# A change to a kernel

A Trainium2 kernel in raw Bass. Each change is traced through the code before it is run; then its result is given, and at the end why.

## The inputs

The reference program's inputs, by name, type and shape:

~~~text
x: float32 [2, 1024, 256]
ctx_1024: float32 [2, 154, 256]
L0_xattn_Wq: float32 [256, 256]
L0_xattn_b_q: float32 [256]
L0_xattn_Wk: float32 [256, 256]
L0_xattn_b_k: float32 [256]
L0_xattn_Wv: float32 [256, 256]
L0_xattn_b_v: float32 [256]
L0_xattn_Wo: float32 [256, 256]
L0_xattn_b_o: float32 [256]
L0_ffn_fast_b: float32 [16, 16]
L0_ffn_w_fc: float32 [1024, 256]
L0_ffn_w_proj: float32 [256, 1024]
L0_ffn_u: float32 [1024, 16]
L0_ffn_v: float32 [16, 256]
L0_ffn_gate: float32 []
L1_xattn_wq_w: float32 [256, 256]
L1_xattn_wk_w: float32 [256, 256]
L1_xattn_wv_w: float32 [256, 256]
L1_xattn_dense_w: float32 [256, 256]
L1_xattn_wq_b: float32 [256]
L1_xattn_wk_b: float32 [256]
L1_xattn_wv_b: float32 [256]
L1_xattn_dense_b: float32 [256]
L1_ffn_w_queries: float32 [256, 256]
L1_ffn_keys: float32 [4, 128, 2, 32]
L1_ffn_down_embed: float32 [4096, 256]
L1_ffn_up_embed: float32 [4096, 256]
L1_ffn_w_gate: float32 [512, 256]
L1_ffn_w_up: float32 [512, 256]
L1_ffn_w_down: float32 [256, 512]
L2_xattn_Wq: float32 [256, 256]
L2_xattn_Wk: float32 [256, 256]
L2_xattn_Wv: float32 [256, 256]
L2_xattn_Wo: float32 [256, 256]
L2_ffn_gate_weight: float32 [8, 256]
L2_ffn_w_gate: float32 [8, 128, 256]
L2_ffn_w_up: float32 [8, 128, 256]
L2_ffn_w_down: float32 [8, 256, 128]
L2_ffn_ws_gate: float32 [256, 256]
L2_ffn_ws_up: float32 [256, 256]
L2_ffn_ws_down: float32 [256, 256]
L3_xattn_Wq: float32 [256, 256]
L3_xattn_bq: float32 [256]
L3_xattn_Wk: float32 [256, 256]
L3_xattn_bk: float32 [256]
L3_xattn_Wv: float32 [256, 256]
L3_xattn_bv: float32 [256]
L3_xattn_Wo: float32 [256, 256]
L3_xattn_bo: float32 [256]
L3_ffn_Wg: float32 [256, 8]
L3_ffn_We: float32 [8, 256, 256]
L3_ffn_be: float32 [8, 256]
~~~

## The kernel

This version passes the check below. Parts that the changes do not touch are left out, as marked.

~~~python
from contextlib import ExitStack
import concourse.bass as bass
import numpy as np
from concourse import mybir
FP, BF, U32 = mybir.dt.float32, mybir.dt.bfloat16, mybir.dt.uint32
ALU, ACT, AX = mybir.AluOpType, mybir.ActivationFunctionType, mybir.AxisListType
P = 128
STOP = None
B, T, D = 2, 1024, 256
S = 154
H, DH = 16, 16
KT = D // P
NCH, CH = 4, 512
TI = CH // P
SR = S - P
SP_ = 160
# ... lines 17 to 19 left out
NKEY, TOPK, PH, NEXP1, INTER = 128, 8, 4, 4096, 512
E2, M2 = 8, 10
E3 = 8
U = SP_ // 16
EXT = T + SP_
TOPC = 6
RING, GRP = 20, 4
NG = PH * TOPK // GRP
Q_PARTS, K_PARTS = (0, 0, 0, 1, 1, 1, 2), (0, 1, 2, 0, 1, 2, 0)
# ... lines 29 to 33 left out
STEPS = dict(kv=(2, 0, 4), attn1=(1, 3, 2, 0, 4, 0, 1), attn2=(0, 2, 3, 0, 2, 1, 1), ffn1=(2, 0, 0, 1, 0, 0, 2),
             ffn2=(2, (1, 1, 1, 0, 1, 1, 1, 1, 1, 0), 0, 4, 2))
# ... lines 36 to 45 left out
def columns(pack):
    at, out = 0, {}
# ... lines 48 to 66 left out
def build(nc, io, stop=None):
# ... lines 68 to 89 left out
    with ctx:
        def sb(name, shape, dt=FP):
            return ctx.enter_context(nc.sbuf_tensor(name, shape, dt))
        def sem(name):
            return ctx.enter_context(nc.semaphore(name))
        x_sb = sb("x_sb", [P, NCH * TI, D])
# ... lines 96 to 107 left out
        KC, KN = columns(CONST_PACK)
# ... lines 109 to 121 left out
        psum = ctx.enter_context(nc.psum_tensor("psum", [P, 8, 512], FP))
        scrq = nc.dram_tensor("scr_queries", (3, D, CH), BF).ap()
        scrk = nc.dram_tensor("scr_keys", (3, D, B * SP_), BF).ap()
        scr1 = nc.dram_tensor("scr_corr", (4, P, T + 16), FP).ap()
        scr2 = nc.dram_tensor("scr_roll", (B, H, 2 * T), FP).ap()
        scrv = nc.dram_tensor("scr_v", (B, SP_, D), FP).ap()
        def bank(i):
            return psum[:, i, :]
        ident = const[:, KC["ident"]]
# ... lines 131 to 135 left out
        def w(name, kt=KT, where=wattn, cols=AC):
            return where[:, cols[name]].rearrange("p (k n) -> p k n", k=kt)
        def keys(b):
            at = b * H * SP_ // 2
            return bufB[:, at:at + H * SP_ // 2].bitcast(BF).rearrange("p (h k) -> p h k", h=H)
        VA_AT = H * SP_
# ... lines 142 to 147 left out
        def vrest(b):
            at = VA_AT + 1024 + b * 512
            return bufB[:, at:at + 512].rearrange("p (g n) -> p g n", g=G4)
        ld_const, ld_x0, ld_x, ld_ctx, ld_rope = (sem(s) for s in ("ld_const", "ld_x0", "ld_x", "ld_ctx", "ld_rope"))
        ld_attn = sem("ld_attn")
        ld_f0, ld_f1, ld_f2, ld_f3 = sem("ld_f0"), sem("ld_f1"), sem("ld_f2"), sem("ld_f3")
        ends = {e: sem(f"end_{e}") for e in ("pe", "act", "dve")}
        ld_late = sem("ld_late")
        fr_var, fr_std, fr_xn, fr_tp, fr_ev = (sem(s) for s in ("fr_var", "fr_std", "fr_xn", "fr_tp", "fr_ev"))
        kv_k, kv_kt, kv_v, kv_z, kv_m, kv_p, kv_wr, kv_rd = (
            sem(s) for s in ("kv_k", "kv_kt", "kv_v", "kv_z", "kv_m", "kv_p", "kv_wr", "kv_rd"))
        sk_q, sk_f, sk_p, sk_wr, sk_rd = (sem(s) for s in ("sk_q", "sk_f", "sk_p", "sk_wr", "sk_rd"))
        at_p1, at_mx, at_mt, at_mts, at_mr, at_s2, at_ex, at_pv = (
            sem(s) for s in ("at_p1", "at_mx", "at_mt", "at_mts", "at_mr", "at_s2", "at_ex", "at_pv"))
        at_ou, at_tt, at_on, at_tb, at_ot, at_wo, at_bo = (
            sem(s) for s in ("at_ou", "at_tt", "at_on", "at_tb", "at_ot", "at_wo", "at_bo"))
        tn_w, tn_z, tn_zs, tn_u, tn_nat, tn_tp, tn_ev = (
            sem(s) for s in ("tn_w", "tn_z", "tn_zs", "tn_u", "tn_nat", "tn_tp", "tn_ev"))
        f0_h, f0_r, f0_sq, f0_y, f0_x = (sem(s) for s in ("f0_h", "f0_r", "f0_sq", "f0_y", "f0_x"))
        f1_q, f1_qt, f1_sim, f1_tk, f1_g, f1_sg, f1_hm, f1_y = (
            sem(s) for s in ("f1_q", "f1_qt", "f1_sim", "f1_tk", "f1_g", "f1_sg", "f1_hm", "f1_y"))
        f1_sc, f1_se, f1_idx, f1_dot, f1_th, f1_acc = (
            sem(s) for s in ("f1_sc", "f1_se", "f1_idx", "f1_dot", "f1_th", "f1_acc"))
# ... lines 171 to 177 stand in the diff
            sem(s) for s in ("k3_k", "k3_kt", "k3_v", "k3_vs", "k3_wr", "k3_rd"))
        q3_q = sem("q3_q")
        co_c, co_s, co_wr, co_rd, co_m = (sem(s) for s in ("co_c", "co_s", "co_wr", "co_rd", "co_m"))
        tp_n, tp_e, tp_r, tp_wr, tp_rd = (sem(s) for s in ("tp_n", "tp_e", "tp_r", "tp_wr", "tp_rd"))
        o3_o, o3_s, o3_y, o3_x, o3_bo = (sem(s) for s in ("o3_o", "o3_s", "o3_y", "o3_x", "o3_bo"))
        own_dve, own_act, own_pool = sem("own_dve"), sem("own_act"), sem("own_pool")
        stored, end_pool = sem("stored"), sem("end_pool")
        block = ctx.enter_context(nc.Block())
# ... lines 186 to 195 left out
        def after_phase(kind, layer):
            name = f"attn{layer or 1}" if kind == "attn" else kind
            return STEPS[name][-1] if name in STEPS else 0
        class Gather:
            def __init__(self):
                self.named = self.taken = 0
            def take(self, count):
                first = self.taken
                self.taken = min(self.named, first + count)
                return range(first, self.taken)
            def rest(self, c):
                return self.take(max(0, (c + 1) * TI * NG - self.taken))
        class Own:
            def __init__(self, eng, s):
                self.eng, self.s, self.n = eng, s, 0
            def mark(self, ins):
                self.n += 1
                ins.then_inc(self.s, 1)
            def wait(self):
                self.eng.wait_ge(self.s, self.n)
            def link(self, ins):
                self.mark(ins)
                self.wait()
        def A(at, n):
            return bufA[:, at:at + n]
# ... lines 221 to 237 left out
        fcnat = raw0[:, F0["fc"]].rearrange("p (m n) -> p m n", m=8)
        projnat = raw0[:, F0["proj"]].rearrange("p (o n) -> p o n", o=2)
        utg = raw0[:, F0["ut"]]
        lowv = ringb[:, F0N:F0N + D]
        absum, hi_th, lo_th, sclip = (ringb[:, at:at + 10] for at in range(F0N + D, F0N + D + 40, 10))
        tplus, tminus = (ringb[:, at:at + HID0] for at in (F0N + D + 40, F0N + D + 40 + HID0))
        hid0 = A(0, 4096).rearrange("p (m n) -> p m n", m=8)
        def f0(name):
# ... lines 246 to 251 stand in the diff
        topv = A(4096, 256).rearrange("p (a r k) -> p a r k", a=2, k=TOPK)
        topi = A(4352, 256).bitcast(U32).rearrange("p (a r k) -> p a r k", a=2, k=TOPK)
        topf = A(4608, 256).rearrange("p (a r k) -> p a r k", a=2, k=TOPK)
        sums = A(4864, 1024).rearrange("p (r i j) -> p r i j", r=16, i=TOPK)
        best = A(6912, 128).rearrange("p (r k) -> p r k", r=16)
        pos = A(0, 128).bitcast(U32)
        pside = [A(128 + 128 * z, 128).bitcast(U32) for z in range(2)]
# ... lines 259 to 264 left out
        dots, thalf, ew = (sb(s, [P, 4, GRP]) for s in ("dots", "thalf", "ew"))
        ring = ringb[:, :].rearrange("p (s n) -> p s n", s=RING)
        def w2(name, kt=KT):
            return w(name, kt, wf, F2)
        sg2 = A(0, 1024).rearrange("p (g n) -> p g n", g=2)
        hm2 = A(1024, 5120).rearrange("p (m n) -> p m n", m=M2)
        sc2 = A(6144, 32)
        tv2 = A(6176, 32).rearrange("p (i k) -> p i k", i=TI)
# ... lines 273 to 280 stand in the diff
        ex3 = A(0, 32)
        mx3 = A(64, 4)
        tv3 = A(96, 32).rearrange("p (i k) -> p i k", i=TI)
        ti3 = A(128, 32).bitcast(U32).rearrange("p (i k) -> p i k", i=TI)
        tf3 = A(160, 32).rearrange("p (i k) -> p i k", i=TI)
        pr3 = A(192, 32)
        s3 = [A(224 + 8 * z, 4) for z in range(4)]
        comb3 = [A(256 + 32 * z, 32).rearrange("p (i e) -> p i e", i=TI) for z in range(3)]
# ... lines 289 to 291 left out
        v3m, v3r = (ringb[:, at:at + 512].rearrange("p (b n) -> p b n", b=B) for at in (7168, 7680))
# ... lines 293 to 303 left out
        def vst(b, g):
            at = 4 * U * P + (2 * b + g) * U * P
            return bufB[:, at:at + U * P].rearrange("p (u n) -> p u n", u=U)
        def roll(a):
            at = 2400 + a * (T + SP_) if a < 2 else (a - 2) * (T + SP_)
            return A(at, T + SP_)
        @block.tensor
        def _(eng):
            mm = eng.matmul
            def front(f):
# ... lines 314 to 320 left out
                for kt in range(KT):
                    for i in range(TI):
                        ins = eng.transpose(psum[:, 6 + kt, i * P:(i + 1) * P], normed(f)[:, i, kt * P:(kt + 1) * P], ident)
# ... lines 324 to 358 left out
            def attn(n, layer, c):
# ... lines 360 to 363 left out
                for u, (i, h0, h1) in enumerate(MAX_UNITS):
# ... lines 365 to 367 left out
                    for h in range(h0, h1):
                        z, at = (h - h0) // 3, (h - h0) % 3 * S
# ... lines 370 to 430 left out
            def tern(n):
# ... lines 432 to 434 left out
                mm(psum[0:RANK, 0, 0:D], f0("fbt")[0:RANK, :], f0("v")[0:RANK, :], start=True, stop=True).then_inc(tn_z, 1)
                eng.wait_ge(tn_zs, 1)
                for m in range(8):
                    if m >= 2:
                        eng.wait_ge(tn_nat, m - 1)
                    mm(psum[:, 1 + m % 2, 0:D], utg[0:RANK, m * P:(m + 1) * P], lowv[0:RANK, :],
                       start=True, stop=True).then_inc(tn_u, 1)
                eng.wait_ge(tn_nat, 8)
                for t in range(8):
                    if t >= 2:
                        eng.wait_ge(tn_ev, t - 1)
                    for z in range(4):
                        if t < 4:
                            kt, m = t // 2, 4 * (t % 2) + z
                            src = fcnat[:, m, kt * P:(kt + 1) * P]
                        else:
                            mo = 4 * (t - 4) + z
                            m, o = mo // 2, mo % 2
                            src = projnat[:, o, m * P:(m + 1) * P]
                        ins = eng.transpose(psum[:, 4 + t % 2, z * P:(z + 1) * P], src, ident)
                    ins.then_inc(tn_tp, 1)
            def ffn0(n, c):
# ... lines 457 to 459 left out
                for m in range(8):
                    if m >= 4:
                        eng.wait_ge(f0_r, 8 * k + m - 3)
                    for kt in range(KT):
                        ins = mm(bank(m % 4), fc_t[:, kt, m * P:(m + 1) * P], x[:, kt, :], start=kt == 0, stop=kt == KT - 1)
# ... lines 465 to 468 left out
                for i in range(TI):
                    if i >= 2:
                        eng.wait_ge(f0_x, 4 * k + i - 1)
                    for m in range(8):
                        ins = mm(psum[:, 4 + i % 2, 0:D], hid0[:, m, i * P:(i + 1) * P], proj_t[:, m, :], start=m == 0, stop=m == 7)
                    ins.then_inc(f0_y, 1)
            def ffn1(n, c):
                k, x = instance(n), xt
                enter(eng, "pe", n)
                eng.wait_ge(ld_f1, 16)
                eng.wait_ge(fr_ev, KT * (front_of[n] + 1))
                for p in range(2):
                    for kt in range(KT):
                        ins = mm(bank(p), w1("wq")[:, kt, p * P:(p + 1) * P], x[:, kt, :], start=kt == 0, stop=kt == KT - 1)
                    ins.then_inc(f1_q, 1)
                eng.wait_ge(f1_qt, 2 * k + 2)
                def similarities(i):
# ... lines 486 to 492 stand in the diff
                for m in range(4):
                    if m:
                        eng.wait_ge(f1_hm, 4 * k + m)
                    for r, name in enumerate(("wg", "wu")):
                        for kt in range(KT):
                            ins = mm(bank(4 + r), w1(name)[:, kt, m * P:(m + 1) * P], x[:, kt, :], start=kt == 0, stop=kt == KT - 1)
                    ins.then_inc(f1_g, 1)
                    if m < 2:
                        similarities(m + 2)
                front(next_front(n))
                stack(stack_of(n))
                eng.wait_ge(f1_tk, 4 * k + 4)
                eng.wait_ge(f1_hm, 4 * k + 4)
                for i in range(TI):
                    for m in range(4):
                        ins = mm(psum[:, i, 0:D], hm1[:, m, i * P:(i + 1) * P], w1("wd", 4)[:, m, :], start=m == 0, stop=m == 3)
                    ins.then_inc(f1_y, 1)
            def ffn2(n, c):
                k, x = instance(n), xt
                enter(eng, "pe", n)
                eng.wait_ge(ld_f2, 16)
                eng.wait_ge(fr_ev, KT * (front_of[n] + 1))
                for i in range(TI):
                    for kt in range(KT):
                        ins = mm(psum[:, 5, i * E2:(i + 1) * E2], x[:, kt, i * P:(i + 1) * P], w2("gate")[:, kt, :],
# ... lines 518 to 546 stand in the diff
                enter(eng, "pe", n)
                eng.wait_ge(ld_f3, 16)
                eng.wait_ge(fr_ev, KT * (front_of[n] + 1))
                for i in range(TI):
                    for kt in range(KT):
                        ins = mm(psum[:, 5, i * E3:(i + 1) * E3], x[:, kt, i * P:(i + 1) * P], w3("gate")[:, kt, :],
                                 start=kt == 0, stop=kt == KT - 1)
                ins.then_inc(f3_lg, 1)
                for y in range(TI * 4):
# ... lines 556 to 558 left out
                    for kt in range(KT):
                        ins = mm(bank(y % 4), x[:, kt, i * P:(i + 1) * P], w3("we")[:, kt, e * 512:(e + 1) * 512],
                                 start=kt == 0, stop=kt == KT - 1)
                    ins.then_inc(f3_y, 1)
                    if y == 3:
                        eng.wait_ge(f3_gt, k + 1)
                        for t in range(TI):
                            ins = eng.transpose(psum[0:E3, 4, t * P:(t + 1) * P], gate3[:, t * E3:(t + 1) * E3], ident)
                        ins.then_inc(f3_gp, 1)
                    if y == 4 * TI - 5:
                        eng.wait_ge(f3_gs, k + 1)
                        for t in range(TI):
                            ins = mm(psum[:, 4 + t // 2, (t % 2) * D:(t % 2 + 1) * D], gatet[0:E3, t * P:(t + 1) * P],
# ... lines 572 to 574 left out
            def kv3(n):
# ... lines 576 to 578 left out
                for g in range(2):
                    for kt in range(KT):
                        ins = mm(psum[:, g, 0:B * S], w("wk", KT, wattn, CC)[:, kt, g * P:(g + 1) * P], ctxt[:, kt, :],
                                 start=kt == 0, stop=kt == KT - 1)
                ins.then_inc(k3_k, 1)
                for b in range(B):
                    for r, (a, z) in enumerate(((0, P), (P, SP_))):
                        o = psum[0:z - a, 2 + b, r * D:(r + 1) * D]
                        for kt in range(KT):
                            mm(o, ctxr[:, kt, b * SP_ + a:b * SP_ + z], w("wv", KT, wattn, CC)[:, kt, :], start=kt == 0, stop=False)
                        ins = mm(o, valid[:, a:z], wattn[0:1, CC["bv"]], start=False, stop=True)
                ins.then_inc(k3_v, 1)
            def q3(n, c):
# ... lines 592 to 594 left out
                for g in range(2):
                    for kt in range(KT):
                        ins = mm(bank(g), w("wq", KT, wattn, CC)[:, kt, g * P:(g + 1) * P], x[:, kt, :], start=kt == 0, stop=kt == KT - 1)
# ... lines 598 to 616 left out
            def out3(n, b):
                enter(eng, "pe", n)
                eng.wait_ge(tp_rd, 32 * (b + 1))
                for g in range(2):
                    for N in range(2):
                        for u in range(U):
                            at = SP_ - 16 * u + N * 512
# ... lines 624 to 643 left out
        def _(eng):
            act = eng.activation
            own = Own(eng, own_act)
            def front(f):
                if f is None:
                    return
                for kt in range(KT):
                    eng.wait_ge(fr_tp, KT * f + kt + 1)
                    act(xt[:, kt, :], bank(6 + kt), ACT.Copy).then_inc(fr_ev, 1)
            def stack(n):
# ... lines 654 to 657 left out
                for g in range(2):
                    act(qf[:, g, :], bank(6 + g), ACT.Identity, bias=bqs[:, g:g + 1], scale=0.25).then_inc(sk_f, 1)
                    act(qparts[:, 0, g, :], bank(6 + g), ACT.Identity, bias=bqs[:, g:g + 1], scale=0.25).then_inc(sk_f, 1)
            gather = Gather()
            def gather_steps(groups):
                for g in groups:
                    eng.wait_ge(f1_dot, g + 1)
                    if g >= 4:
                        eng.wait_ge(f1_acc, g - 3)
                    act(thalf[:, g % 4, :], dots[:, g % 4, :], ACT.Tanh, scale=0.5).then_inc(f1_th, 1)
# ... lines 668 to 692 left out
            def attn(n, layer, c):
# ... lines 694 to 697 left out
                act(mt[0:H, :], psum[0:H, 0, :], ACT.Copy).then_inc(at_mts, 1)
# ... lines 699 to 701 left out
                def unload(G):
                    eng.wait_ge(at_pv, 4 * k + G + 1)
                    act(oun[:, G, :], bank(5), ACT.Copy).then_inc(at_ou, 1)
                for G in range(G4):
# ... lines 706 to 712 left out
                    act(p[:, 4, :], bank(4), ACT.Exp, bias=padrow).then_inc(at_ex, 1)
# ... lines 714 to 728 left out
                for g in range(2):
                    eng.wait_ge(at_tb, 2 * k + g + 1)
                    act(ot[:, g, :], bank(4 + g), ACT.Copy).then_inc(at_ot, 1)
# ... lines 732 to 736 left out
            def tern(n):
                enter(eng, "act", n)
                eng.wait_ge(tn_z, 1)
                act(lowv[0:RANK, :], psum[0:RANK, 0, 0:D], ACT.Copy).then_inc(tn_zs, 1)
                for t in range(8):
# ... lines 742 to 748 left out
                    act(dst, bank(4 + t % 2), ACT.Copy).then_inc(tn_ev, 1)
            def ffn0(n, c):
# ... lines 751 to 753 left out
                for m in range(8):
                    eng.wait_ge(f0_h, 8 * k + m + 1)
                    act(hid0[:, m, :], bank(m % 4), ACT.Relu).then_inc(f0_r, 1)
                front(next_front(n))
                stack(stack_of(n))
            def ffn1(n, c):
# ... lines 760 to 762 left out
                for p in range(2):
                    eng.wait_ge(f1_q, 2 * k + p + 1)
                    act(q1[:, p, :], bank(p), ACT.Copy).then_inc(f1_qt, 1)
                gather_steps(gather.take(STEPS["ffn1"][0]))
                for m in range(4):
                    eng.wait_ge(f1_g, 4 * k + m + 1)
                    act(sg1[:, m % 2, :], bank(4), ACT.Silu).then_inc(f1_sg, 1)
                    if m == 1:
                        gather_steps(gather.take(STEPS["ffn1"][1]))
                gather_steps(gather.take(STEPS["ffn1"][2]))
# ... lines 773 to 776 left out
                gather_steps(gather.take(STEPS["ffn1"][3]))
                gather_steps(gather.take(STEPS["ffn1"][4]))
                gather.named += TI * NG
                gather_steps(gather.take(STEPS["ffn1"][5]))
            def ffn2(n, c):
                k = instance(n)
                enter(eng, "act", n)
                eng.wait_ge(f2_lg, k + 1)
                act(sc2[:, :], psum[:, 5, 0:TI * E2], ACT.Sigmoid).then_inc(f2_sc, 1)
                gather_steps(gather.take(STEPS["ffn2"][0]))
                for m in range(M2):
                    eng.wait_ge(f2_g, M2 * k + m + 1)
# ... lines 789 to 797 stand in the diff
                deviation(next_front(n))
                front(next_front(n))
                gather_steps(gather.take(STEPS["ffn2"][3]))
                stack(stack_of(n))
                for _ in range(TI):
                    gather_steps(gather.take(STEPS["ffn2"][2]))
            def ffn3(n, c):
                k = instance(n)
# ... lines 806 to 810 left out
                act(gatet[0:E3, :], psum[0:E3, 4, :], ACT.Copy).then_inc(f3_gs, 1)
                front(next_front(n))
            def kv3(n):
# ... lines 814 to 820 left out
                for b in range(B):
                    act(v3m[:, b, :], psum[:, 2 + b, 0:D], ACT.Copy).then_inc(k3_vs, 1)
                    act(v3r[0:32, b, :], psum[0:32, 2 + b, D:2 * D], ACT.Copy).then_inc(k3_vs, 1)
            def q3(n, c):
# ... lines 825 to 828 left out
                at = (c % 2) * CH
                for g in range(2):
                    bias = wattn[:, CC["bq"].start + g:CC["bq"].start + g + 1]
                    act(qx[:, g, at:at + CH], bank(g), ACT.Identity, bias=bias)
# ... lines 833 to 838 left out
            def corr(n, b):
# ... lines 840 to 843 left out
                for g in range(2):
                    eng.wait_ge(co_c, 2 * b + g + 1)
                    act(c1[g][:, 0:T], psum[:, 2 * g:2 * g + 2, :].rearrange("p a n -> p (a n)"), ACT.Copy).then_inc(co_s, 1)
                    act(c1[g][:, T:T + 16], psum[:, 2 * g, 0:16], ACT.Copy).then_inc(co_s, 1)
            def out3(n, b):
                enter(eng, "act", n)
                deviation(next_front(n))
                for g in range(2):
                    for N in range(2):
                        eng.wait_ge(o3_o, 4 * b + 2 * g + N + 1)
                        act(ot3[:, g, N * 512:(N + 1) * 512], bank(2 * g + N), ACT.Copy).then_inc(o3_s, 1)
# ... lines 855 to 864 left out
        def _(eng):
            own = Own(eng, own_dve)
            tt, ts, stt = eng.tensor_tensor, eng.tensor_scalar, eng.scalar_tensor_tensor
# ... lines 868 to 877 left out
            def step(g, more):
                c, s, at = g // (TI * NG), g % 4, g % (TI * NG) * GRP
# ... lines 880 to 901 left out
            def gather_steps(groups):
                for g in groups:
                    eng.wait_ge(gathered[g % (RING // GRP)], 16 * GRP * (g // (RING // GRP) + 1))
                    if g > len(added):
                        step(g - 1, True)
                    else:
                        for j in range(GRP):
                            ins = dot(g, j)
                        ins.then_inc(f1_dot, 1)
# ... lines 911 to 917 left out
            def front(f):
# ... lines 919 to 933 left out
                ts(vare[:, :], mv[:, :, 1], EPS, None, ALU.add).then_inc(fr_var, 1)
# ... lines 935 to 944 left out
            def add_x(c, i, src):
                return tt(x_sb[:, c * TI + i, :], x_sb[:, c * TI + i, :], src, ALU.add)
# ... lines 947 to 950 left out
            def stack(n):
# ... lines 952 to 954 left out
                if layer == 2:
                    eng.wait_ge(sk_q, k + 1)
                    eng.wait_ge(kv_wr, 16 * (layer + 1))
                    at = (c % 2) * CH
# ... lines 959 to 968 left out
            def kv(n, layer):
# ... lines 970 to 978 left out
                eng.sem_inc(kv_m, 1)
# ... lines 980 to 1003 left out
            def attn(n, layer, c):
                k = instance(n)
                enter(eng, "dve", n)
                for u, (i, h0, h1) in enumerate(MAX_UNITS):
# ... lines 1008 to 1012 left out
                    else:
# ... lines 1014 to 1016 left out
                        eng.sem_inc(at_mx, 1)
# ... lines 1018 to 1028 left out
                for G in range(G4):
# ... lines 1030 to 1032 left out
                    tt(onorm[:, :, G * 4 * DH:(G + 1) * 4 * DH].rearrange("p i (j d) -> p i j d", j=4), sums_and_values[:, :, :, 0:DH],
                       cast(oden[:, G].unsqueeze(3), [P, TI, 4, DH]), ALU.mult).then_inc(at_on, 1)
                    if G == 1:
                        gather_steps(gather.take(STEPS[f"attn{layer or 1}"][3]))
                gather_steps(gather.take(STEPS[f"attn{layer or 1}"][4]))
                if layer == 0:
                    eng.wait_ge(at_bo, k + 1)
                for i in range(TI):
                    eng.wait_ge(at_wo, 4 * k + i + 1)
                    own.mark(add_x(c, i, psum[:, i, 0:D]))
# ... lines 1043 to 1045 left out
                gather_steps(gather.take(STEPS[f"attn{layer or 1}"][5]))
            def scales():
                eng.wait_ge(ld_f0, 16)
                own.mark(eng.tensor_reduce(absum[:, 0:8], fcnat, AX.X, ALU.add, apply_absolute_value=True))
                own.link(eng.tensor_reduce(absum[:, 8:10], projnat, AX.X, ALU.add, apply_absolute_value=True))
                own.mark(ts(sclip[:, 0:8], absum[:, 0:8], 1.0 / D, 1e-5, ALU.mult, ALU.max))
                own.link(ts(sclip[:, 8:10], absum[:, 8:10], 1.0 / HID0, 1e-5, ALU.mult, ALU.max))
                own.mark(ts(hi_th, sclip, 0.5, None, ALU.mult))
                own.link(ts(lo_th, sclip, -0.5, None, ALU.mult))
            def ternary(rows):
                for r in rows:
                    nat, n_ = (fcnat[:, r, :], D) if r < 8 else (projnat[:, r - 8, :], HID0)
                    own.mark(ts(tplus[:, 0:n_], nat, hi_th[:, r:r + 1], sclip[:, r:r + 1], ALU.is_gt, ALU.mult))
                    own.link(ts(tminus[:, 0:n_], nat, lo_th[:, r:r + 1], sclip[:, r:r + 1], ALU.is_lt, ALU.mult))
                    own.link(tt(nat, tplus[:, 0:n_], tminus[:, 0:n_], ALU.subtract))
            def tern(n):
                enter(eng, "dve", n)
                ts(utg[0:RANK, :], utg[0:RANK, :], f0("gate")[0:RANK, :], None, ALU.mult).then_inc(tn_w, 1)
                for r in range(8):
                    eng.wait_ge(tn_u, r + 1)
                    tt(fcnat[:, r, :], fcnat[:, r, :], psum[:, 1 + r % 2, 0:D], ALU.add).then_inc(tn_nat, 1)
            def ffn0(n, c):
# ... lines 1068 to 1070 left out
                for m in range(8):
                    eng.wait_ge(f0_r, 8 * k + m + 1)
                    tt(hid0[:, m, :], hid0[:, m, :], hid0[:, m, :], ALU.mult).then_inc(f0_sq, 1)
                stack(stack_of(n))
                for i in range(TI):
                    eng.wait_ge(f0_y, 4 * k + i + 1)
                    add_x(c, i, psum[:, 4 + i % 2, 0:D]).then_inc(f0_x, 1)
            def ffn1(n, c):
                k = instance(n)
                enter(eng, "dve", n)
                front(next_front(n))
                gather_steps(gather.take(STEPS["ffn1"][0]))
                for i in range(TI):
# ... lines 1084 to 1095 stand in the diff
                    if i % 2:
                        gather_steps(gather.take(STEPS["ffn1"][1 + i // 2]))
                eng.wait_ge(f1_tk, 4 * k + 4)
                own.mark(eng.tensor_copy(topf, topi))
                R = 16
                own.link(tt(sums, cast(topv[:, 0].unsqueeze(3), [P, R, 8, 8]), cast(topv[:, 1].unsqueeze(2), [P, R, 8, 8]), ALU.add))
                for r in range(R):
                    own.mark(eng.max(best[:, r, :], sums[:, r].rearrange("p i j -> p (i j)")))
                own.wait()
                ex = ex1.rearrange("p (r k) -> p r k", r=R)
                tt(ex, best, cast(best[:, :, 0:1], [P, R, 8]), ALU.subtract).then_inc(f1_sc, 1)
                for r in range(R):
                    own.mark(eng.max_index(pos[:, r * 8:r * 8 + 8], best[:, r, :], sums[:, r].rearrange("p i j -> p (i j)")))
                own.wait()
                stack(stack_of(n))
                gather_steps(gather.take(STEPS["ffn1"][3]))
                own.mark(ts(pside[0], pos, 3, None, ALU.logical_shift_right))
                own.link(ts(pside[1], pos, 7, None, ALU.bitwise_and))
                for z in range(2):
                    own.mark(eng.tensor_copy(psidef[z], pside[z]))
                own.wait()
                for z in range(2):
                    own.mark(tt(eq[z].rearrange("p r k j -> p (r k) j"), cast(psidef[z].unsqueeze(2), [P, P, 8]),
                                cast(iota8.unsqueeze(1), [P, P, 8]), ALU.is_equal))
                own.wait()
                for z in range(2):
                    own.mark(tt(eq[z], eq[z], cast(topf[:, z].unsqueeze(2), [P, R, 8, 8]), ALU.mult))
                own.wait()
                for z in range(2):
                    own.mark(eng.reduce_sum(pick[z], eq[z].rearrange("p r k j -> p (r k) j"), AX.X))
                own.wait()
                own.link(stt(rowf, pick[0], float(NKEY), pick[1], ALU.mult, ALU.add))
                gather_steps(gather.take(STEPS["ffn1"][4]))
# ... lines 1129 to 1132 left out
                tt(prob[c % 3][:, :].rearrange("p (r k) -> p r k", r=R), ex, cast(erec.unsqueeze(2), [P, R, 8]), ALU.mult).then_inc(f1_idx, 1)
                for i in range(TI):
                    eng.wait_ge(f1_y, 4 * k + i + 1)
                    own.mark(add_x(c, i, psum[:, i, 0:D]))
                own.wait()
                gather.named += TI * NG
                gather_steps(gather.take(STEPS["ffn1"][5]))
            def ffn2(n, c):
                k = instance(n)
                enter(eng, "dve", n)
                gather_steps(gather.take(STEPS["ffn2"][0]))
                eng.wait_ge(f2_sc, k + 1)
                best_two(sc2, tv2, ti2, tf2)
                own.link(tt(s2[0], tv2[:, :, 0], tv2[:, :, 1], ALU.add))
                own.link(ts(s2[1], s2[0], 1e-20, None, ALU.add))
# ... lines 1148 to 1171 stand in the diff
                own.wait()
                for i in range(TI):
                    own.mark(eng.max_index(ti[:, i, :], tv[:, i, :], src[:, i * 8:(i + 1) * 8]))
                own.wait()
                own.link(eng.tensor_copy(tf, ti))
            def spread(comb, tv, tf, scale):
                shape = [P, TI, 8]
                for r in range(2):
                    own.mark(tt(comb[r], cast(tf[:, :, r:r + 1], shape), cast(iota8.unsqueeze(1), shape), ALU.is_equal))
                own.wait()
                for r in range(2):
                    own.mark(tt(comb[r], comb[r], cast(tv[:, :, r:r + 1], shape), ALU.mult))
                own.wait()
                own.link(tt(comb[2], comb[0], comb[1], ALU.add))
                own.link(tt(comb[0], comb[2], cast(scale.unsqueeze(2), shape), ALU.mult))
            def ffn3(n, c):
# ... lines 1188 to 1195 left out
                tt(ex, lg, cast(mx3.unsqueeze(2), shape), ALU.subtract).then_inc(f3_ls, 1)
# ... lines 1197 to 1199 left out
                own.link(tt(pr3.rearrange("p (i e) -> p i e", i=TI), ex, cast(s3[1].unsqueeze(2), shape), ALU.mult))
                best_two(pr3, tv3, ti3, tf3)
                own.link(tt(s3[2], tv3[:, :, 0], tv3[:, :, 1], ALU.add))
                own.link(eng.reciprocal(s3[3], s3[2]))
                spread(comb3, tv3, tf3, s3[3])
                eng.sem_inc(f3_gt, 1)
                for y in range(TI * 4):
                    i, K = y // 4, TI * 4 * k + y
                    if y == 4 * TI - 4:
                        eng.wait_ge(f3_b, k + 1)
                        eng.wait_ge(f3_x, K)
                        for t in range(TI):
                            own.mark(add_x(c, t, psum[:, 4 + t // 2, (t % 2) * D:(t % 2 + 1) * D]))
                        own.wait()
                    eng.wait_ge(f3_y, K + 1)
                    if y % 4:
                        eng.wait_ge(f3_x, K)
                    for r in range(2):
                        e = 2 * (y % 4) + r
                        ins = stt(x_sb[:, c * TI + i, :], psum[:, y % 4, r * D:(r + 1) * D], comb3[0][:, i, e:e + 1],
                                  x_sb[:, c * TI + i, :], ALU.mult, ALU.add)
# ... lines 1221 to 1223 left out
            def kv3(n):
# ... lines 1225 to 1232 left out
                for b in range(B):
                    for g in range(2):
                        src = k3t[:, g, b * SP_:(b + 1) * SP_].rearrange("p (u s) -> p u s", u=U)
                        tt(kst(b, g).rearrange("p u (h s) -> p u h s", h=8), cast(src.unsqueeze(2), shape), mask, ALU.mult)
            def top(b):
# ... lines 1238 to 1244 left out
                tt(topw[r, :], topm[r, :], cast(topm[r, 0:1], [H, 8]), ALU.subtract).then_inc(tp_n, 1)
# ... lines 1246 to 1259 left out
                eng.sem_inc(tp_r, 1)
            def out3(n, b):
# ... lines 1262 to 1266 left out
                for i in range(8):
                    eng.wait_ge(o3_y, 8 * b + i + 1)
                    add_x(2 * b, i, psum[:, 4 + i % 2, 0:D]).then_inc(o3_x, 1)
# ... lines 1270 to 1290 left out
        def _(eng):
# ... lines 1292 to 1309 left out
            def fetch(g):
                c, s, at = g // (TI * NG), g % (RING // GRP), g % (TI * NG) * GRP
# ... lines 1312 to 1324 left out
        def _(eng):
            loads = {}
            def load(dst, src, s):
                loads[s.name] = (s, loads.get(s.name, (s, 0))[1] + 16)
                eng.dma_start(dst, src).then_inc(s, 16)
# ... lines 1330 to 1348 left out
            def top(b):
# ... lines 1350 to 1353 left out
                for g in range(2):
                    src = bass.AP(scr2.tensor, (H * b + 8 * g) * 2 * T + T - SP_ - 15, [[2 * T, 8], [1, 16], [1, T + SP_]])
                    eng.dma_start(roll(2 * b + g), src).then_inc(tp_rd, 16)
# ... lines 1357 to 1362 left out
            for n, (kind, layer, c) in enumerate(phases):
                if kind == "kv":
# ... lines 1365 to 1370 left out
                    for z in range(NB):
                        for b in range(B):
                            src = scrk[K_PARTS[z]].rearrange("(h d) (b s) -> b d h s", d=DH, b=B)[b]
                            eng.dma_start(keys(b)[z * DH:(z + 1) * DH], src).then_inc(kv_rd, 16)
# ... lines 1375 to 1379 left out
                if kind == "kv3":
# ... lines 1381 to 1386 left out
                    for b in range(B):
                        for g in range(2):
                            src = scrv[b].rearrange("(u s) (a h d) -> a h s u d", s=16, a=2, d=DH)[g]
                            for h in range(8):
                                eng.dma_start(v3s[h * 16:(h + 1) * 16, 2 * b + g], src[h]).then_inc(k3_rd, 16)
                if kind == "corr":
# ... lines 1393 to 1398 left out
                    for g in range(2):
                        a = 2 * layer + g
                        eng.wait_ge(co_wr, 16 * 2 * (layer + 1))
                        src = bass.AP(scr1.tensor, a * P * (T + 16), [[16 * (T + 16), 8], [T + 17, 16], [1, T]])
                        eng.dma_start(c2[a], src).then_inc(co_rd, 16)
                if kind == "out3" and layer < B - 1:
                    top(layer + 1)
                if kind == "ffn3" or (stop is not None and n == len(phases) - 1):
                    eng.wait_ge(ends["dve"], n + 1)
                    for q in ([c] if kind == "ffn3" else range(NCH)):
                        eng.dma_start(io["out"].rearrange("(i p) d -> p i d", p=P)[:, q * TI:(q + 1) * TI, :],
                                      x_sb[:, q * TI:(q + 1) * TI, :]).then_inc(stored, 16)
# ... lines 1411 to 1466 left out
def kernel(**inputs):
# ... lines 1468 to 1491 left out
    keys = np.zeros((2, PH, 32, PH, NKEY), np.float32)
# ... lines 1493 to 1497 left out
    gu = np.stack([np.concatenate([f2["w_gate"], f2["ws_gate"].reshape(2, P, D)]),
                   np.concatenate([f2["w_up"], f2["ws_up"].reshape(2, P, D)])], axis=1)
    down = np.concatenate([f2["w_down"].transpose(2, 0, 1), f2["ws_down"].T.reshape(2, P, D).transpose(1, 0, 2)], axis=1)
# ... lines 1501 to 1504 left out
    ins, io = {}, {}
# ... lines 1506 to 1512 left out
~~~

## The check

Each version is built for the chip and then run in the instruction-level simulator with its race detector on. The run must end, and the outputs must be finite and agree with the reference within bounds. A version can fail by a data race, a semaphore race, a deadlock, NaN or inf, wrong values, a read of memory that it has not written, or a refusal by the build. The simulator fills memory that was never written with NaN and refuses most reads of bytes that still belong to an earlier tile.

## Change 1, to the kernel above

~~~diff
--- before.py
+++ after.py
@@ -171,7 +171,6 @@
         gathered = [sem(f"gathered{i}") for i in range(RING // GRP)]
         f2_lg, f2_sc, f2_g, f2_sg, f2_hm, f2_y, f2_x = (
             sem(s) for s in ("f2_lg", "f2_sc", "f2_g", "f2_sg", "f2_hm", "f2_y", "f2_x"))
-        f2_cb, f2_ct, f2_cs, f2_bc = (sem(s) for s in ("f2_cb", "f2_ct", "f2_cs", "f2_bc"))
         f3_lg, f3_ls, f3_ex, f3_gt, f3_gp, f3_gs, f3_b, f3_y, f3_x = (
             sem(s) for s in ("f3_lg", "f3_ls", "f3_ex", "f3_gt", "f3_gp", "f3_gs", "f3_b", "f3_y", "f3_x"))
         k3_k, k3_kt, k3_v, k3_vs, k3_wr, k3_rd = (
@@ -246,6 +245,9 @@
             return raw0[:, F0[name]]
         def w1(name, kt=KT):
             return w(name, kt, wf, F1)
+        def sims(i, p, h):
+            at = ((i % 2) * 2 + p) * NKEY
+            return psum[:, h, at:at + NKEY]
         q1 = A(0, 1024).rearrange("p (g n) -> p g n", g=2)
         sg1 = A(1024, 1024).rearrange("p (g n) -> p g n", g=2)
         hm1 = A(2048, 2048).rearrange("p (m n) -> p m n", m=4)
@@ -273,8 +275,6 @@
         ti2 = A(6208, 32).bitcast(U32).rearrange("p (i k) -> p i k", i=TI)
         tf2 = A(6240, 32).rearrange("p (i k) -> p i k", i=TI)
         s2 = [A(6272 + 8 * z, 4) for z in range(4)]
-        combt = A(6400, 512)
-        ORDER2 = (8, 9, 0, 1, 2, 3, 4, 5, 6, 7)
         comb2 = [A(6304 + 32 * z, 32).rearrange("p (i e) -> p i e", i=TI) for z in range(3)]
         def w3(name, kt=KT):
             return w(name, kt, wf, F3)
@@ -486,7 +486,10 @@
                     if i >= 2:
                         eng.wait_ge(f1_tk, 4 * k + i - 1)
                     for p in range(2):
-                        ins = mm(bank(2 * (i % 2) + p), q1[:, p, i * P:(i + 1) * P], w1("keys")[:, p, :], start=True, stop=True)
+                        for h in range(PH):
+                            r = slice(32 * h, 32 * h + 32)
+                            ins = mm(sims(i, p, h), q1[r, p, i * P:(i + 1) * P], w1("keys")[r, p, h * NKEY:(h + 1) * NKEY],
+                                     start=True, stop=True)
                     ins.then_inc(f1_sim, 1)
                 similarities(0)
                 similarities(1)
@@ -518,29 +521,24 @@
                                  start=kt == 0, stop=kt == KT - 1)
                 ins.then_inc(f2_lg, 1)
                 gu = w2("gu").rearrange("p k (m r n) -> p k m r n", m=M2, r=2)
-                for t, m in enumerate(ORDER2):
-                    if t >= 2:
-                        eng.wait_ge(f2_hm, M2 * k + t - 1)
+                for m in range(M2):
+                    if m >= 2:
+                        eng.wait_ge(f2_hm, M2 * k + m - 1)
                     for r in range(2):
                         for kt in range(KT):
-                            ins = mm(bank(2 * (t % 2) + r), gu[:, kt, m, r, :], x[:, kt, :], start=kt == 0, stop=kt == KT - 1)
+                            ins = mm(bank(2 * (m % 2) + r), gu[:, kt, m, r, :], x[:, kt, :], start=kt == 0, stop=kt == KT - 1)
                     ins.then_inc(f2_g, 1)
-                    if t == 2:
-                        eng.wait_ge(f2_cb, k + 1)
-                        for i in range(TI):
-                            ins = eng.transpose(psum[0:E2, 4, i * P:(i + 1) * P], comb2[0][:, i, :], ident)
-                        ins.then_inc(f2_ct, 1)
-                        eng.wait_ge(f2_cs, k + 1)
-                    if m < E2:
-                        mm(bank(4 + m % 2), ident[0:E2, m:m + 1].broadcast_to([E2, P]), combt[0:E2, :],
-                           start=True, stop=True).then_inc(f2_bc, 1)
                 front(next_front(n))
                 stack(stack_of(n))
                 eng.wait_ge(f2_hm, M2 * (k + 1))
                 down = w2("down", M2)
-                for i in range(TI):
-                    for m in range(M2):
-                        ins = mm(psum[:, i, 0:D], hm2[:, m, i * P:(i + 1) * P], down[:, m, :], start=m == 0, stop=m == M2 - 1)
+                for y in range(TI * 9):
+                    i, e = y // 9, y % 9
+                    if y >= 5:
+                        eng.wait_ge(f2_x, TI * 9 * k + y - 4)
+                    ms = (8, 9) if e == 8 else (e,)
+                    for m in ms:
+                        ins = mm(psum[:, y % 5, 0:D], hm2[:, m, i * P:(i + 1) * P], down[:, m, :], start=m == ms[0], stop=m == ms[-1])
                     ins.then_inc(f2_y, 1)
             def ffn3(n, c):
                 k, x = instance(n), xt
@@ -789,9 +787,6 @@
                     if m >= 2:
                         eng.wait_ge(f2_hm, M2 * k + m - 1)
                     act(sg2[:, m % 2, :], bank(2 * (m % 2)), ACT.Silu).then_inc(f2_sg, 1)
-                    if m == 2:
-                        eng.wait_ge(f2_ct, k + 1)
-                        act(combt[0:E2, :], psum[0:E2, 4, :], ACT.Copy).then_inc(f2_cs, 1)
                     if m:
                         gather_steps(gather.take(STEPS["ffn2"][1][m - 1]))
                 gather_steps(gather.take(STEPS["ffn2"][1][M2 - 1]))
@@ -1084,12 +1079,11 @@
                     eng.wait_ge(f1_sim, 4 * k + i + 1)
                     for p in range(2):
                         for h in range(PH):
-                            own.mark(eng.max(topv[:, p, i * PH + h, :], psum[:, 2 * (i % 2) + p, h * NKEY:(h + 1) * NKEY]))
+                            own.mark(eng.max(topv[:, p, i * PH + h, :], sims(i, p, h)))
                     own.wait()
                     for p in range(2):
                         for h in range(PH):
-                            ins = eng.max_index(topi[:, p, i * PH + h, :], topv[:, p, i * PH + h, :],
-                                                psum[:, 2 * (i % 2) + p, h * NKEY:(h + 1) * NKEY])
+                            ins = eng.max_index(topi[:, p, i * PH + h, :], topv[:, p, i * PH + h, :], sims(i, p, h))
                     ins.then_inc(f1_tk, 1)
                     eng.wait_ge(f1_sg, 4 * k + i + 1)
                     tt(hm1[:, i, :], sg1[:, i % 2, :], bank(5), ALU.mult).then_inc(f1_hm, 1)
@@ -1148,24 +1142,24 @@
                 own.link(eng.reciprocal(s2[2], s2[1]))
                 own.link(ts(s2[3], s2[2], 2.5, None, ALU.mult))
                 spread(comb2, tv2, tf2, s2[3])
-                eng.sem_inc(f2_cb, 1)
-                for t, m in enumerate(ORDER2):
-                    eng.wait_ge(f2_sg, M2 * k + t + 1)
-                    u = bank(2 * (t % 2) + 1)
-                    if m >= E2:
-                        tt(hm2[:, m, :], sg2[:, t % 2, :], u, ALU.mult).then_inc(f2_hm, 1)
-                    else:
-                        own.link(tt(hm2[:, m, :], sg2[:, t % 2, :], u, ALU.mult))
-                        eng.wait_ge(f2_bc, E2 * k + m + 1)
-                        tt(hm2[:, m, :], hm2[:, m, :], bank(4 + m % 2), ALU.mult).then_inc(f2_hm, 1)
-                    gather_steps(gather.take(STEPS["ffn2"][1][t]))
+                for m in range(M2):
+                    eng.wait_ge(f2_sg, M2 * k + m + 1)
+                    tt(hm2[:, m, :], sg2[:, m % 2, :], bank(2 * (m % 2) + 1), ALU.mult).then_inc(f2_hm, 1)
+                    gather_steps(gather.take(STEPS["ffn2"][1][m]))
                 front(next_front(n))
                 gather_steps(gather.take(STEPS["ffn2"][3]))
                 stack(stack_of(n))
-                for i in range(TI):
-                    eng.wait_ge(f2_y, TI * k + i + 1)
-                    add_x(c, i, psum[:, i, 0:D]).then_inc(f2_x, 1)
-                    gather_steps(gather.take(STEPS["ffn2"][2]))
+                for y in range(TI * 9):
+                    i, e, K = y // 9, y % 9, TI * 9 * k + y
+                    eng.wait_ge(f2_y, K + 1)
+                    if e:
+                        eng.wait_ge(f2_x, K)
+                    src = psum[:, y % 5, 0:D]
+                    ins = add_x(c, i, src) if e == 8 else stt(
+                        x_sb[:, c * TI + i, :], src, comb2[0][:, i, e:e + 1], x_sb[:, c * TI + i, :], ALU.mult, ALU.add)
+                    ins.then_inc(f2_x, 1)
+                    if e == 8:
+                        gather_steps(gather.take(STEPS["ffn2"][2]))
             def best_two(src, tv, ti, tf):
                 for i in range(TI):
                     own.mark(eng.max(tv[:, i, :], src[:, i * 8:(i + 1) * 8]))
~~~

### Trace

1. Hunks in order.
 - Semaphores `f2_cb, f2_ct, f2_cs, f2_bc` are removed.
 - `sims(i, p, h)` is added: bank `h`, columns `((i % 2) * 2 + p) * 128` onward.
 - `combt` (A 6400..6912) and `ORDER2` are removed.
 - PE `similarities`: one K=128, N=512 matmul per `p` becomes four K=32, N=128 matmuls on partitions `32h..32h+32`, into `sims`.
 - PE `ffn2`: plain order of `m`, no transpose and no broadcast; the down product becomes 36 groups over banks `y % 5`, gated by `f2_x`.
 - ACT `ffn2`: the copy into `combt` goes.
 - DVE `ffn1`: `max` and `max_index` read `sims`.
 - DVE `ffn2`: `hm2` is unscaled, and 36 accumulations into `x_sb` use `comb2[0]` as scalar.

2. Removed semaphores. PE waited on `f2_cb` and `f2_cs`, ACT on `f2_ct`, DVE on `f2_bc`. Each of those waits is deleted in the same diff along with its increment. No printed line still uses the four names, `combt` or `ORDER2`. Nothing is left waiting for them.

3. Similarity values. The old code multiplied all 128 partitions of `q1[:, p]` by `keys[:, p, :]`, whose host array is `(2, PH, 32, PH, NKEY)`, with head on both the row and the column side. The lines that fill it are left out; its zeros outside the filled part fit a block-diagonal layout, in which rows `32h..32h+32` and columns `h*128..(h+1)*128` hold the head's block. The new product takes exactly that block. Operand starts 0, 32, 64, 96 are the row tiles that the Trainium skill's TensorE page names, and both operands share the start.

4. Do different row tiles share a bank? The PSUM page warns that two TensorE writes from different row tiles may not hit one bank at the same time. Row tile `h` always writes bank `h`: `p=0,h=3` goes to bank 3 and `p=1,h=0` to bank 0. Among these similarity products one bank sees only one row tile, so the PE-against-PE hazard is absent between them. `start=True` clears bits over the bank, not data, and each product is a single start/stop matmul, so the neighbouring columns keep their results.

5. PE against DVE on those banks. Where does each `i` land?
 - i=0: banks 0..3, columns 0..255 (p=0 at 0, p=1 at 128).
 - i=1: banks 0..3, columns 256..511.
 - i=2: columns 0..255 again; i=3: columns 256..511.

 Before the change `2 * (i % 2) + p` gave banks 0,1 for even `i` and banks 2,3 for odd. The double buffer was split by bank; now it is split by column inside every bank.

6. First trips, k=0. PE runs `similarities(0)`, whose last matmul (p=1, h=3) raises `f1_sim` to 1. It then runs `similarities(1)`. The guard is `if i >= 2: eng.wait_ge(f1_tk, 4 * k + i - 1)`, so i=1 waits for nothing. DVE passes `eng.wait_ge(f1_sim, 4 * k + i + 1)` at 1 and issues `eng.max(topv[:, 0, 0, :], sims(0, 0, 0))`, a read of bank 0, columns 0..127, all partitions. Meanwhile PE writes `sims(1, 0, 0)`: bank 0, columns 256..383, all partitions. No wait on either side orders that write with that read. The same holds for banks 1, 2 and 3.

7. Could another wait order them? DVE's preceding work is `front(next_front(n))` and `gather_steps(...)`. These may delay DVE, but no printed line makes DVE wait for `f1_sim` 2 before i=0's reads. In the other direction, PE's i=1 has no wait on `f1_tk`.

 Middle trip: `similarities(2)` follows the m=0 gate group and waits `f1_tk >= 1`, which covers DVE's reads of i=0. Right after that increment, DVE waits `f1_sg >= 1` for `hm1`, then `f1_sim >= 2`, and reads `sims(1, ...)` in columns 256..511 of banks 0..3. PE is then free to write `sims(2, ...)` into columns 0..255 of the same banks.

 Last trip: `similarities(3)` waits `f1_tk >= 2`, while DVE reads `sims(2, ...)` under `f1_sim >= 3`. The same unordered pair stands again.

8. Do disjoint columns excuse this? The PSUM page says a TensorE write and a VectorE read on one bank and quadrant collide whichever bytes they touch, and hardware does not arbitrate. Both accesses here span all 128 partitions, so all four quadrants coincide. This is a PSUM bank conflict with no ordering semaphore, met in the first `ffn1` instance.

9. Byte hazards on `sims`: i=2 overwrites the columns of i=0 after `f1_tk >= 1`; that increment sits on the last `max_index` of i=0. The bytes themselves are safe, so only the bank is contested. The later down product writes `psum[:, i, 0:D]` after `f1_tk >= 4k+4`, when all reads are done.

10. `ffn2` gate loop: at m=2 PE waits `f2_hm >= 1`; DVE raises it after reading bank 1 and after `f2_sg >= 1`, which covers ACT's read of bank 0. Banks 0,1 are free. At m=9 the wait is 8, which covers m=7. ACT's wait `f2_hm >= m-1` protects `sg2[:, m % 2]` likewise.

11. `ffn2` down loop: y=0..4 take banks 0..4 after `f2_hm >= 10(k+1)`, so the gate banks are finished. y=5 reuses bank 0 and waits `f2_x >= 1`, y=0's accumulation. y=35 reuses bank 0 (y=30) and waits for 31. DVE waits `f2_y >= K+1`; the last count is 36 per instance on both sides. Neighbouring products are in different banks, so PE and DVE never meet in one. No cycle arises: PE needs accumulation y-5 while DVE needs product y.

12. `stt` reads one PSUM tensor, a `[P, 1]` SBUF scalar and `x_sb`; that is legal. The chain on `x_sb[:, c*TI+i]` is ordered by `f2_x >= K` for e>0. `comb2[0]` is closed by the `own.link` at the end of `spread`. It must outlive `front` and `stack`, whose scratch lines are left out. Scaling after the down product is linear, and e=8 sums both shared parts unscaled, so the values agree. A left-out wait on `f2_x` counting four per instance cannot be excluded.

13. Weighing: the `ffn2` rewrite looks sound in the printed lines, with small doubt about unseen `f2_x` users and scratch. The `ffn1` rewrite turns bank-wise double buffering into column-wise, leaving TensorE writes and VectorE reads of banks 0..3 unordered at every i. The unordered pair exists on every schedule, although whether it overlaps in time depends on DVE's delay. The forecast is a reported race of the bank-conflict kind, in `ffn1`.

Verdict before the run: it fails with a data race (chance of passing: 13 in 100).

### Result

The version failed with a data race.

~~~text
PsumBankConflict: PSUM bank conflict (core 0): DVE READ(psum) and the earlier PE WRITE(psum) both use PSUM bank 0, partitions 0-31, and nothing orders them: the earlier instruction is PE instruction #1182 and engine DVE is only synchronized with PE instructions through #1177.
Prior Instruction I-1544 :  PE Matmult out=[dt.float32@psum_set+384:[[4096, 128], [1, 128]]] in=[dt.float32@wf_set+1024:[[7696, 32], [1, 128]], dt.float32@bufA_set+640:[[8832, 32], [1, 128]]] start_tensor_calc=True stop_tensor_calc=True tile_size=(32, 128) tile_position=(0, 0) 
Current Instruction I-7045 : DVE Max wait:S[f1_sim]>=1 out=[dt.float32@bufA_set+4096:[[8832, 128], [1, 8]]] in=[dt.float32@psum_set:[[4096, 128], [1, 128]]]  update:S[own_dve]++1
~~~

## Trying a fix

Steps 6 to 8 found this: DVE Max I-7045, released by f1_sim>=1, reads bank 0 while PE Matmult I-1544 (psum_set+384, similarities(1), p=1, h=0) is unordered with it. Each similarities(i) after the first must wait for f1_tk of i-1, since all trips share banks 0 to 3.

~~~diff
--- before.py
+++ after.py
@@ -484,6 +484,6 @@
                 eng.wait_ge(f1_qt, 2 * k + 2)
                 def similarities(i):
-                    if i >= 2:
-                        eng.wait_ge(f1_tk, 4 * k + i - 1)
+                    if i:
+                        eng.wait_ge(f1_tk, 4 * k + i)
                     for p in range(2):
                         for h in range(PH):
~~~

PE now writes banks 0 to 3 only after DVE has finished the preceding i, so write and read alternate. The waits close no visible cycle: similarities(2) and similarities(3) come after f1_g counts 1 and 2, which free DVE through f1_sg. The remaining risk lies in ffn2, never reached in this run: comb2[0] must outlive the left-out scratch of front and stack, and an unseen f2_x count may exist. Passing remains more likely. Chance of passing: 82 in 100.

The patched version passed the check.

The run confirms that the guard orders the writes to banks 0 to 3 and that no left-out `f2_x` count or scratch fails the check; the patched version was not run on a chip. This cures the fault and gives up the overlap of `similarities(i)` with the reads of the preceding `i`. The `i % 2` columns in `sims` no longer buy anything. The forecast's "never reached in this run" guesses at the left-out phase order.

## Why change 1 failed

The rule that decides goes by bank and quadrant, not by bytes; the message and the Trainium skill's PSUM page both state it. Before the change, `bank(2 * (i % 2) + p)` gave adjacent `i` different banks, and that made the weak wait `4 * k + i - 1` enough. The page measured such overlaps returning wrong reads with an error, so a chip would be harmed when the two overlap in time (not run).

The trace in hindsight. The trace's forecast was right. Steps 5 to 8 decided it. Step 6's pair and the reported one differ only in `p`.

Step 13 is false where it says "unordered at every i": the reads at `i` = 0, 1 and 2 meet the writes of `i` = 1, 2 and 3. After `similarities(3)` the printed lines of `ffn1` write banks 0 to 3 again only behind `eng.wait_ge(f1_tk, 4 * k + 4)`, so the reads of `i` = 3 are ordered there.

Step 1 is false where it says that 36 accumulations use `comb2[0]` as scalar: only the 32 with `e` below 8 do, and the four with `e == 8` are plain `add_x` additions, as step 12 has it.

Step 3 rested on left-out host lines, and step 12 on left-out scratch and a possible `f2_x` count of four. The patched version keeps these changes and passed, so the check met no fault in them. No second fault showed.

To carry over. When a PSUM double buffer moves from separate banks to column ranges inside one bank, check that the producer's wait covers the reads of the immediately preceding trip, since TensorE and VectorE conflict by bank and quadrant even on disjoint columns.
